# First version of a raw-Bass two-layer directed-GCN kernel: graph pairs interleaved over four steps, rotating PSUM banks, hand-counted semaphores

A Trainium2 kernel in raw Bass, reviewed for correctness before it was run.

## The reference

~~~python
import numpy as np
import jax
import jax.numpy as jnp
def _softmax(x, axis=-1):
    return jax.nn.softmax(x, axis=axis)
def _gelu(x):
    return jax.nn.gelu(x, approximate=True)
def _silu(x):
    return jax.nn.silu(x)
def _sigmoid(x):
    return jax.nn.sigmoid(x)
def _layernorm(x, axis=-1, eps=1e-05):
    m = jnp.mean(x, axis=axis, keepdims=True)
    v = jnp.var(x, axis=axis, keepdims=True)
    return (x - m) / jnp.sqrt(v + eps)
def _scatter_add(tgt, idx, src, axis=0):
    return tgt.at[idx].add(src)
def _segment_sum(src, seg, n):
    return jax.ops.segment_sum(src, seg, n)
kernel_name = 'mk_adj_preln_d1_adj_r2_6f2ef9'
def setup_inputs(seed: int=0):
    np.random.seed(seed)
    _w = jnp.asarray
    def _rec_inputs():
        import jax
        import jax.numpy as jnp
        _gk = jax.random.key(seed)
        x = -0.0001538 + 1 * jax.random.normal(jax.random.fold_in(_gk, 1), (16, 512, 384), jnp.float32)
        _a = jax.random.bernoulli(jax.random.fold_in(_gk, 2), 0.015625, (16, 512, 512))
        _af = _a.astype(jnp.float32)
        adj = _af
        return (x, adj)
    x, adj = _rec_inputs()
    def _L0_gnn_setup():
        import jax, jax.numpy as jnp
        import numpy as np
        LN_EPS = 1e-12
        def _digcn_forward(hidden_state, adjacency_matrix, Wl, bl, Ws, bs, Wr, br, ln_w, ln_b):
            B, S, D = hidden_state.shape
            temper = jnp.asarray(D, jnp.float32) ** 0.5
            i = jnp.arange(S)
            upper = (i[None, :] > i[:, None]).astype(hidden_state.dtype)
            lower = (i[None, :] < i[:, None]).astype(hidden_state.dtype)
            def layer(h, params):
                wl, b_l, ws, b_s, wr, b_r, g, beta = params
                u = jnp.einsum('bid,bjd->bij', h, h) / temper
                a = jax.nn.softmax(u, axis=-1)
                delta = a * adjacency_matrix
                attn = delta / (jnp.sum(delta, axis=-1, keepdims=True) + 1e-10)
                hl = h @ wl.T + b_l
                hs = h @ ws.T + b_s
                hr = h @ wr.T + b_r
                diag_a = jnp.diagonal(attn, axis1=1, axis2=2)
                ctx = jnp.einsum('bij,bjd->bid', attn * upper, hl) + diag_a[..., None] * hs + jnp.einsum('bij,bjd->bid', attn * lower, hr)
                mean = ctx.mean(-1, keepdims=True)
                var = ctx.var(-1, keepdims=True)
                o = (ctx - mean) / jnp.sqrt(var + LN_EPS) * g + beta
                return (jax.nn.relu(o), None)
            out, _ = jax.lax.scan(layer, hidden_state, (Wl, bl, Ws, bs, Wr, br, ln_w, ln_b))
            return out
        key = jax.random.key(seed)
        ks = jax.random.split(key, 6)
        B, S, D, L = (8, 512, 384, 2)
        scale = (1.0 / D) ** 0.5
        hidden_state = jax.random.normal(ks[0], (B, S, D), jnp.float32)
        adjacency_matrix = (jax.random.uniform(ks[1], (B, S, S)) < 0.05).astype(jnp.float32)
        Wl = jax.random.normal(ks[2], (L, D, D), jnp.float32) * scale
        Ws = jax.random.normal(ks[3], (L, D, D), jnp.float32) * scale
        Wr = jax.random.normal(ks[4], (L, D, D), jnp.float32) * scale
        bl = jnp.zeros((L, D), jnp.float32)
        bs = jnp.zeros((L, D), jnp.float32)
        br = jnp.zeros((L, D), jnp.float32)
        ln_w = jnp.ones((L, D), jnp.float32)
        ln_b = jnp.zeros((L, D), jnp.float32)
        return dict(hidden_state=hidden_state, adjacency_matrix=adjacency_matrix, Wl=Wl, bl=bl, Ws=Ws, bs=bs, Wr=Wr, br=br, ln_w=ln_w, ln_b=ln_b)
    _L0_gnn_all = _L0_gnn_setup()
    _L0_gnn_in = {k: v for k, v in _L0_gnn_all.items() if k in ('Wl', 'bl', 'Ws', 'bs', 'Wr', 'br', 'ln_w', 'ln_b')}
    del _L0_gnn_all
    return {'x': x, 'adj': adj, 'L0_gnn_Wl': _L0_gnn_in['Wl'], 'L0_gnn_bl': _L0_gnn_in['bl'], 'L0_gnn_Ws': _L0_gnn_in['Ws'], 'L0_gnn_bs': _L0_gnn_in['bs'], 'L0_gnn_Wr': _L0_gnn_in['Wr'], 'L0_gnn_br': _L0_gnn_in['br'], 'L0_gnn_ln_w': _L0_gnn_in['ln_w'], 'L0_gnn_ln_b': _L0_gnn_in['ln_b']}
def reference(x, adj, L0_gnn_Wl, L0_gnn_bl, L0_gnn_Ws, L0_gnn_bs, L0_gnn_Wr, L0_gnn_br, L0_gnn_ln_w, L0_gnn_ln_b):
    import jax
    import jax.numpy as jnp
    def _L0_gnn_ref(hidden_state, adjacency_matrix, Wl, bl, Ws, bs, Wr, br, ln_w, ln_b):
        import jax, jax.numpy as jnp
        import numpy as np
        LN_EPS = 1e-12
        def _digcn_forward(hidden_state, adjacency_matrix, Wl, bl, Ws, bs, Wr, br, ln_w, ln_b):
            B, S, D = hidden_state.shape
            temper = jnp.asarray(D, jnp.float32) ** 0.5
            i = jnp.arange(S)
            upper = (i[None, :] > i[:, None]).astype(hidden_state.dtype)
            lower = (i[None, :] < i[:, None]).astype(hidden_state.dtype)
            def layer(h, params):
                wl, b_l, ws, b_s, wr, b_r, g, beta = params
                u = jnp.einsum('bid,bjd->bij', h, h) / temper
                a = jax.nn.softmax(u, axis=-1)
                delta = a * adjacency_matrix
                attn = delta / (jnp.sum(delta, axis=-1, keepdims=True) + 1e-10)
                hl = h @ wl.T + b_l
                hs = h @ ws.T + b_s
                hr = h @ wr.T + b_r
                diag_a = jnp.diagonal(attn, axis1=1, axis2=2)
                ctx = jnp.einsum('bij,bjd->bid', attn * upper, hl) + diag_a[..., None] * hs + jnp.einsum('bij,bjd->bid', attn * lower, hr)
                mean = ctx.mean(-1, keepdims=True)
                var = ctx.var(-1, keepdims=True)
                o = (ctx - mean) / jnp.sqrt(var + LN_EPS) * g + beta
                return (jax.nn.relu(o), None)
            out, _ = jax.lax.scan(layer, hidden_state, (Wl, bl, Ws, bs, Wr, br, ln_w, ln_b))
            return out
        return _digcn_forward(hidden_state, adjacency_matrix, Wl, bl, Ws, bs, Wr, br, ln_w, ln_b)
    h = jnp.maximum(_layernorm(x, axis=-1), 0.0)
    x = x + _L0_gnn_ref(h, adj, L0_gnn_Wl, L0_gnn_bl, L0_gnn_Ws, L0_gnn_bs, L0_gnn_Wr, L0_gnn_br, L0_gnn_ln_w, L0_gnn_ln_b)
    return x
_drawn_inputs = setup_inputs
def setup_inputs(seed=0):
    import zlib
    import numpy as np
    out = dict(_drawn_inputs(seed))
    spreads = {'L0_gnn_bl': (0.0, 0.1),
     'L0_gnn_bs': (0.0, 0.581),
     'L0_gnn_br': (0.0, 0.1),
     'L0_gnn_ln_w': (1.0, 0.2),
     'L0_gnn_ln_b': (0.0, 0.1)}
    factors = {}
    for name, (base, spread) in spreads.items():
        noise = np.random.default_rng([zlib.crc32(name.encode()), seed]).standard_normal(out[name].shape)
        drawn = base * np.exp(spread * noise) if base else spread * noise
        out[name] = jnp.asarray(drawn.astype(out[name].dtype))
    for name, factor in factors.items():
        out[name] = (out[name] * factor).astype(out[name].dtype)
    return out
~~~

## The kernel

A first version; none has passed the check yet.

The kernel runs layer norm, ReLU and two attention-GCN layers with a residual for 16 graphs. Two graphs are in flight per trip, so one graph's projections, scores and transposes overlap the other's layer-norm tail. Matmuls use float32r high and low parts to keep near-fp32 accuracy, and the score matrix is computed only in its upper blocks and mirrored by PE transposes. Four score banks and four rotating banks carry all PE output, with closed-form semaphore counts per trip, step and unit. The last pair is peeled from the loop so that it prefetches nothing.

~~~python
from contextlib import ExitStack
import concourse.bass as bass
from concourse import mybir
F32 = mybir.dt.float32
F32R = mybir.dt.float32r
ALU = mybir.AluOpType
ACT = mybir.ActivationFunctionType
P = 128
def build_digcn(nc, x, adj, wl_t, bl, ws_t, bs, wr_t, br, ln_w, ln_b, out):
    n_graphs, n_rows, dim = x.shape
    layers = wl_t.shape[0]
    pairs = n_graphs // 2
    TILES = n_rows // P
    KB = dim // P
    scale = 1.0 / float(dim) ** 0.5
    STEPS = 2 * layers
    assert (TILES, layers) == (4, 2)
    def unit_p(t, proj):
        return 3 * t + proj
    def unit_t(db):
        return 3 * TILES + db
    C_ORDER = [("E", 0), ("E", 1), ("C", 0), ("E", 2), ("C", 1), ("E", 3), ("C", 2), ("C", 3)]
    def unit_e(i):
        return 3 * TILES + KB + C_ORDER.index(("E", i))
    def unit_c(i):
        return 3 * TILES + KB + C_ORDER.index(("C", i))
    UNITS = 3 * TILES + KB + len(C_ORDER)
    ROT = 4
    assert (UNITS * STEPS) % ROT == 0
    CREDIT = 8
    FREED0 = CREDIT + KB
    off_at = [0, 3 * P, 5 * P]
    ctx = ExitStack()
    with ctx:
        def sb(name, shape, dt=F32):
            return ctx.enter_context(nc.sbuf_tensor(name, shape, dt))
        def sem(name):
            return ctx.enter_context(nc.semaphore(name))
        ident = sb("ident", [P, P])
        tri = sb("tri", [P, 2, P])
        minus_half = sb("minus_half", [P, TILES])
        minus_one = sb("minus_one", [P, TILES])
        w_hi = sb("w_hi", [P, layers, KB, 3 * dim], F32R)
        w_lo = sb("w_lo", [P, layers, KB, 3 * dim], F32R)
        w_stage = sb("w_stage", [P, 3 * dim])
        bias = sb("bias", [P, layers, 3, dim])
        gamma = sb("gamma", [P, layers, dim])
        beta = sb("beta", [P, layers, dim])
        x_sb = [sb(f"x_{g}", [P, TILES, dim]) for g in "ab"]
        adj_sb = [sb(f"adj_{g}", [P, TILES, n_rows]) for g in "ab"]
        h = sb("h", [P, TILES, dim])
        ht_hi = sb("ht_hi", [P, 2, KB, n_rows], F32R)
        ht_lo = sb("ht_lo", [P, 2, KB, n_rows], F32R)
        u_off = sb("u_off", [P, 6 * P])
        e_sb = sb("e_sb", [P, TILES, n_rows])
        proj = sb("proj", [P, 2, 2 * dim])
        hw_hi = sb("hw_hi", [P, TILES, 2 * dim], F32R)
        hw_lo = sb("hw_lo", [P, TILES, 2 * dim], F32R)
        hs = sb("hs", [P, TILES, dim])
        et_hi = sb("et_hi", [P, 2, n_rows], F32R)
        et_lo = sb("et_lo", [P, 2, n_rows], F32R)
        dg = sb("dg", [P, 2, 2, 2, P], F32R)
        z = sb("z", [P, TILES, dim])
        diag_junk = sb("diag_junk", [P, TILES, P])
        neg_max = sb("neg_max", [P, TILES])
        z_sum = sb("z_sum", [P, TILES])
        e_sum = sb("e_sum", [P, TILES])
        e_diag = sb("e_diag", [P, TILES])
        den = sb("den", [P, TILES])
        recip = sb("recip", [P, TILES])
        recip_sq = sb("recip_sq", [P, TILES])
        neg_recip = sb("neg_recip", [P, TILES])
        stats = sb("stats", [P, TILES, 6])
        mv = sb("mv", [P, TILES, 2])
        var_eps = sb("var_eps", [P, TILES])
        rstd = sb("rstd", [P, TILES])
        ln_scale = sb("ln_scale", [P, TILES])
        neg_scale = sb("neg_scale", [P, TILES])
        ln_shift = sb("ln_shift", [P, TILES])
        x_stats = sb("x_stats", [P, TILES, 6])
        x_mv = sb("x_mv", [P, TILES, 2])
        x_var_eps = sb("x_var_eps", [P, TILES])
        x_rstd = sb("x_rstd", [P, TILES])
        x_neg_rstd = sb("x_neg_rstd", [P, TILES])
        x_shift = sb("x_shift", [P, TILES])
        u_ps = [ctx.enter_context(nc.psum_tensor(f"u_ps{t}", [P, n_rows], F32)) for t in range(TILES)]
        rot_ps = [ctx.enter_context(nc.psum_tensor(f"rot_ps{t}", [P, n_rows], F32)) for t in range(ROT)]
        u_raw = sem("u_raw")
        u_full = sem("u_full")
        unit_ready = sem("unit_ready")
        off_copied = sem("off_copied")
        exp_done = sem("exp_done")
        hw_hi_done = sem("hw_hi_done")
        hw_lo_done = sem("hw_lo_done")
        h_done = sem("h_done")
        ht_hi_done = sem("ht_hi_done")
        et_hi_done = sem("et_hi_done")
        z_done = sem("z_done")
        max_done = sem("max_done")
        masked = sem("masked")
        diag_done = sem("diag_done")
        recip_done = sem("recip_done")
        bank_freed = sem("bank_freed")
        stats_done = sem("stats_done")
        aggr_done = sem("aggr_done")
        var_done = sem("var_done")
        final_done = sem("final_done")
        dg_done = sem("dg_done")
        coef_chain = sem("coef_chain")
        gamma_done = sem("gamma_done")
        affine_done = sem("affine_done")
        x_stats_done = sem("x_stats_done")
        x_chain = sem("x_chain")
        x_loaded = [sem(f"x_loaded_{g}") for g in "ab"]
        adj_loaded = [sem(f"adj_loaded_{g}") for g in "ab"]
        out_stored = sem("out_stored")
        consts = sem("consts")
        vec_loaded = sem("vec_loaded")
        w_loaded = [sem("w_loaded_even"), sem("w_loaded_odd")]
        w_hi_done = sem("w_hi_done")
        w_lo0_done = sem("w_lo0_done")
        w_lo1_done = sem("w_lo1_done")
        XS = 2 * TILES + 1
        def bank(s, unit):
            return rot_ps[(UNITS * s + unit) % ROT]
        def value(per_step, it, s, count):
            return it * (STEPS * per_step) + (per_step * s + count)
        def ready(it, s, unit):
            return value(UNITS, it, s, KB + unit + 1)
        def freed(it, s, unit):
            return value(UNITS, it, s, FREED0 + unit + 1)
        def all_pairs(eng, body):
            if pairs > 1:
                with eng.Fori(0, pairs - 1) as it:
                    body(it, False)
            body(pairs - 1, True)
        def rows(dram, graph):
            return dram[graph].rearrange("(t p) n -> p t n", p=P)
        w_parts = [wl_t, wr_t, ws_t]
        chunks = [(layer, kb) for layer in range(layers) for kb in range(KB)]
        z_flat = z[:, :, :].rearrange("p t n -> p (t n)")
        w_stages = [w_stage[:, :], z_flat[:, 0:3 * dim]]
        block = ctx.enter_context(nc.Block())
        @block.sync
        def _(sp):
            def load_w(c):
                layer, kb = chunks[c]
                for n, part in enumerate(w_parts):
                    sp.dma_start(w_stages[c % 2][:, n * dim:(n + 1) * dim],
                                 part[layer, kb * P:(kb + 1) * P, :]).then_inc(w_loaded[c % 2], 16)
            sp.dma_start(x_sb[0][:, :, :], rows(x, 0)).then_inc(x_loaded[0], 16)
            load_w(0)
            load_w(1)
            sp.dma_start(adj_sb[0][:, :, :], rows(adj, 0)).then_inc(adj_loaded[0], 16)
            for tile, vec in ((bias[:, :, 0, :], bl), (bias[:, :, 1, :], br), (bias[:, :, 2, :], bs),
                              (gamma[:, :, :], ln_w), (beta[:, :, :], ln_b)):
                sp.dma_start(tile, vec.partition_broadcast(P)).then_inc(vec_loaded, 16)
            sp.dma_start(x_sb[1][:, :, :], rows(x, 1)).then_inc(x_loaded[1], 16)
            for c in range(2, len(chunks)):
                if c - 2 < KB:
                    sp.wait_ge(w_lo0_done, c - 1)
                else:
                    sp.wait_ge(w_lo1_done, c - 1 - KB)
                load_w(c)
            sp.dma_start(adj_sb[1][:, :, :], rows(adj, 1)).then_inc(adj_loaded[1], 16)
            def pair(it, last):
                for g in range(2):
                    s = 2 + g
                    if not last:
                        sp.wait_ge(masked, value(TILES, it, s, TILES))
                        sp.dma_start(adj_sb[g][:, :, :], rows(adj, it * 2 + (2 + g))).then_inc(adj_loaded[g], 16)
                    sp.wait_ge(final_done, it * (2 * TILES) + TILES * (g + 1))
                    sp.dma_start(rows(out, it * 2 + g), z[:, :, :]).then_inc(out_stored, 16)
                    if not last:
                        sp.dma_start(x_sb[g][:, :, :], rows(x, it * 2 + (2 + g))).then_inc(x_loaded[g], 16)
            all_pairs(sp, pair)
            sp.wait_ge(out_stored, 16 * n_graphs)
        @block.tensor
        def _(pe):
            def products(dst, pairs_of_operands, first=True, last=True):
                n = len(pairs_of_operands)
                for m, (a_hi, a_lo, b_hi, b_lo) in enumerate(pairs_of_operands):
                    pe.matmul(dst, a_hi, b_hi, start=first and m == 0, stop=False)
                    pe.matmul(dst, a_hi, b_lo, start=False, stop=False)
                    done = pe.matmul(dst, a_lo, b_hi, start=False, stop=last and m == n - 1)
                return done
            def transpose_h(s, db):
                for t in range(TILES):
                    done = pe.transpose(bank(s, unit_t(db))[:, t * P:(t + 1) * P],
                                        h[:, t, db * P:(db + 1) * P], ident[:, :])
                done.then_inc(unit_ready, 1)
            pe.wait_ge(consts, 6)
            pe.wait_ge(h_done, TILES)
            for db in range(KB):
                for t in range(TILES):
                    done = pe.transpose(rot_ps[(db - KB) % ROT][:, t * P:(t + 1) * P],
                                        h[:, t, db * P:(db + 1) * P], ident[:, :])
                done.then_inc(unit_ready, 1)
            pe.wait_ge(bank_freed, FREED0)
            def step(it, s, last):
                cur, layer = s % 2, s // 2
                a_t = [ht_hi[:, cur], ht_lo[:, cur]]
                def project(t, n):
                    pe.wait_ge(bank_freed, freed(it, s, unit_p(t, n) - ROT))
                    lo, hi = t * P, (t + 1) * P
                    cols = slice(n * dim, (n + 1) * dim)
                    products(bank(s, unit_p(t, n))[:, 0:dim],
                             [(a_t[0][:, kb, lo:hi], a_t[1][:, kb, lo:hi],
                               w_hi[:, layer, kb, cols], w_lo[:, layer, kb, cols])
                              for kb in range(KB)]).then_inc(unit_ready, 1)
                pe.wait_ge(exp_done, value(TILES, it, s, 0))
                pe.wait_ge(bank_freed, value(UNITS, it, s, FREED0 + unit_t(KB - 1) + 1 - UNITS))
                for t in range(TILES):
                    lo, hi = t * P, (t + 1) * P
                    products(u_ps[t][:, lo:n_rows],
                             [(a_t[0][:, kb, lo:hi], a_t[1][:, kb, lo:hi],
                               a_t[0][:, kb, lo:n_rows], a_t[1][:, kb, lo:n_rows])
                              for kb in range(KB)]).then_inc(u_raw, 1)
                if s == 0:
                    pe.wait_ge(w_lo0_done, KB)
                if s == 2:
                    pe.wait_ge(w_lo1_done, KB)
                project(0, 0)
                project(0, 1)
                for t in range(1, TILES):
                    pe.wait_ge(off_copied, value(3, it, s, min(t + 1, 3)))
                    for above in range(t):
                        at = off_at[above] + (t - above - 1) * P
                        done = pe.transpose(u_ps[t][:, above * P:(above + 1) * P],
                                            u_off[:, at:at + P], ident[:, :])
                    done.then_inc(u_full, 1)
                for t in range(TILES):
                    for n in range(3):
                        if (t, n) not in ((0, 0), (0, 1)):
                            project(t, n)
                if not (last and s == STEPS - 1):
                    pe.wait_ge(h_done, value(TILES, it, s, 2 * TILES))
                    for db in range(KB):
                        pe.wait_ge(bank_freed, freed(it, s, unit_t(db) - ROT))
                        transpose_h(s, db)
                for kind, i in C_ORDER:
                    if kind == "E":
                        pe.wait_ge(masked, value(TILES, it, s, i + 1))
                        pe.wait_ge(bank_freed, freed(it, s, unit_e(i) - ROT))
                        for j in range(TILES):
                            done = pe.transpose(bank(s, unit_e(i))[:, j * P:(j + 1) * P],
                                                e_sb[:, i, j * P:(j + 1) * P], ident[:, :])
                        done.then_inc(unit_ready, 1)
                        continue
                    if i == 0:
                        pe.wait_ge(hw_lo_done, value(TILES, it, s, TILES))
                    pe.wait_ge(bank_freed, freed(it, s, unit_e(i)))
                    dst = bank(s, unit_c(i))[:, 0:dim]
                    off_diagonal = [(et_hi[:, i % 2, j * P:(j + 1) * P], et_lo[:, i % 2, j * P:(j + 1) * P],
                                     hw_hi[:, j, (j < i) * dim:((j < i) + 1) * dim],
                                     hw_lo[:, j, (j < i) * dim:((j < i) + 1) * dim])
                                    for j in range(TILES) if j != i]
                    products(dst, off_diagonal, last=False)
                    pe.wait_ge(dg_done, value(2 * TILES, it, s, 2 * (i + 1)))
                    diagonal = [(dg[:, i % 2, 0, n, :], dg[:, i % 2, 1, n, :],
                                 hw_hi[:, i, n * dim:(n + 1) * dim], hw_lo[:, i, n * dim:(n + 1) * dim])
                                for n in range(2)]
                    products(dst, diagonal, first=False).then_inc(unit_ready, 1)
            all_pairs(pe, lambda it, last: [step(it, s, last) for s in range(STEPS)])
        @block.scalar
        def _(act):
            def x_norm(count, g):
                act.wait_ge(x_chain, count * 3)
                for t in range(TILES):
                    act.activation(h[:, t, :], x_sb[g][:, t, :], ACT.Relu, bias=x_shift[:, t:t + 1],
                                   scale=x_rstd[:, t:t + 1]).then_inc(h_done, 1)
            def split_ht(parity, banks):
                for db, (src, count, _) in enumerate(banks):
                    act.wait_ge(unit_ready, count)
                    act.activation(ht_hi[:, parity, db, :], src, ACT.Copy).then_inc(ht_hi_done, 1)
            x_norm(1, 0)
            split_ht(0, [(rot_ps[(db - KB) % ROT][:, :], db + 1, None) for db in range(KB)])
            for c, (layer, kb) in enumerate(chunks):
                act.wait_ge(w_loaded[c % 2], 48 * (c // 2 + 1))
                act.activation(w_hi[:, layer, kb, :], w_stages[c % 2], ACT.Copy).then_inc(w_hi_done, 1)
            def step(it, s, last):
                layer = s // 2
                def copy_off(t):
                    act.wait_ge(u_raw, value(TILES, it, s, t + 1))
                    width = (TILES - 1 - t) * P
                    act.activation(u_off[:, off_at[t]:off_at[t] + width], u_ps[t][:, (t + 1) * P:n_rows],
                                   ACT.Copy).then_inc(off_copied, 1)
                def exp(t):
                    act.wait_ge(max_done, value(TILES, it, s, t + 1))
                    act.activation(e_sb[:, t, :], u_ps[t][:, :], ACT.Exp, bias=neg_max[:, t:t + 1],
                                   scale=scale, accum_out=z_sum[:, t:t + 1]).then_inc(exp_done, 1)
                copy_off(0)
                copy_off(1)
                exp(0)
                copy_off(2)
                for t in range(1, TILES):
                    exp(t)
                for t in range(TILES):
                    act.wait_ge(bank_freed, freed(it, s, unit_p(t, 1)))
                    act.activation(hw_hi[:, t, :], proj[:, t % 2, :], ACT.Copy).then_inc(hw_hi_done, 1)
                if s in (1, 2):
                    for t in range(TILES):
                        act.wait_ge(affine_done, value(TILES, it, s, t + 1 - TILES))
                        act.activation(h[:, t, :], z[:, t, :], ACT.Relu).then_inc(h_done, 1)
                elif s == 0:
                    x_norm(it * 2 + 2, 1)
                elif not last:
                    x_norm(it * 2 + 3, 0)
                if not (last and s == STEPS - 1):
                    split_ht(1 - s % 2, [(bank(s, unit_t(db))[:, :], ready(it, s, unit_t(db)), None)
                                         for db in range(KB)])
                for i in range(TILES):
                    act.wait_ge(unit_ready, ready(it, s, unit_e(i)))
                    act.activation(et_hi[:, i % 2, :], bank(s, unit_e(i))[:, :], ACT.Copy).then_inc(et_hi_done, 1)
                if s in (0, 3):
                    act.wait_ge(out_stored, it * 32 + 16 * (s == 3))
                else:
                    act.wait_ge(h_done, value(TILES, it, s, 2 * TILES))
                act.wait_ge(coef_chain, value(4, it, s, 4))
                for t in range(TILES):
                    act.activation(z[:, t, :], hs[:, t, :], ACT.Identity, bias=ln_shift[:, t:t + 1],
                                   scale=ln_scale[:, t:t + 1]).then_inc(z_done, 1)
            all_pairs(act, lambda it, last: [step(it, s, last) for s in range(STEPS)])
        @block.vector
        def _(dve):
            def x_statistics(count, g):
                base = (count - 1) * XS
                for t in range(TILES):
                    dve.bn_stats(x_stats[:, t, :], x_sb[g][:, t, :]).then_inc(x_stats_done, 1)
                for t in range(TILES):
                    dve.wait_ge(x_stats_done, base + (t + 1))
                    dve.bn_aggr(x_mv[:, t, :], x_stats[:, t, :]).then_inc(x_stats_done, 1)
                dve.wait_ge(x_stats_done, base + 2 * TILES)
                dve.tensor_scalar(x_var_eps[:, :], x_mv[:, :, 1], 1e-5, None, ALU.add).then_inc(x_stats_done, 1)
            def low_part(dst, src, hi):
                dve.tensor_tensor(dst, src, hi.bitcast(F32), ALU.subtract).then_inc(bank_freed, 1)
            def split_ht(parity, banks):
                for db, (src, count) in enumerate(banks):
                    dve.wait_ge(ht_hi_done, count)
                    low_part(ht_lo[:, parity, db, :], src, ht_hi[:, parity, db, :])
            dve.memset(diag_junk[:, :, :], 0.0).then_inc(bank_freed, CREDIT)
            dve.wait_ge(x_loaded[0], 16)
            x_statistics(1, 0)
            split_ht(0, [(rot_ps[(db - KB) % ROT][:, :], db + 1) for db in range(KB)])
            for c in range(KB):
                dve.wait_ge(w_hi_done, c + 1)
                dve.tensor_tensor(w_lo[:, 0, c, :], w_stages[c % 2], w_hi[:, 0, c, :].bitcast(F32),
                                  ALU.subtract).then_inc(w_lo0_done, 1)
            dve.wait_ge(consts, 6)
            dve.wait_ge(vec_loaded, 5 * 16)
            dve.wait_ge(bank_freed, CREDIT)
            def step(it, s, last):
                g, layer = s % 2, s // 2
                def row_max(t):
                    if t == 0:
                        dve.wait_ge(off_copied, value(3, it, s, 1))
                    else:
                        dve.wait_ge(u_full, value(3, it, s, t))
                    dve.tensor_scalar(e_sb[:, t, :], u_ps[t][:, :], -scale, None, ALU.mult, ALU.min,
                                      accum_out=neg_max[:, t:t + 1]).then_inc(max_done, 1)
                def mask(t):
                    if t == 0:
                        dve.wait_ge(adj_loaded[g], it * 16 + 16)
                    dve.wait_ge(exp_done, value(TILES, it, s, t + 1))
                    dve.scalar_tensor_tensor(out=e_sb[:, t, :], in0=e_sb[:, t, :], scalar=1.0,
                                             in1=adj_sb[g][:, t, :], op0=ALU.mult, op1=ALU.mult,
                                             accum_out=e_sum[:, t:t + 1]).then_inc(masked, 1)
                def project(t, n):
                    dve.wait_ge(unit_ready, ready(it, s, unit_p(t, n)))
                    if n == 2:
                        if t == 0:
                            dve.wait_ge(z_done, value(TILES, it, s, 0))
                        dst = hs[:, t, :]
                    else:
                        if n == 0:
                            dve.wait_ge(hw_lo_done, value(TILES, it, s, max(0, t - 1)))
                        dst = proj[:, t % 2, n * dim:(n + 1) * dim]
                    dve.tensor_tensor(dst, bank(s, unit_p(t, n))[:, 0:dim], bias[:, layer, n, :],
                                      ALU.add).then_inc(bank_freed, 1)
                def diagonal(t):
                    dve.wait_ge(masked, value(TILES, it, s, t + 1))
                    dve.scalar_tensor_tensor(out=diag_junk[:, t, :], in0=e_sb[:, t, t * P:(t + 1) * P],
                                             scalar=1.0, in1=ident[:, :], op0=ALU.mult, op1=ALU.mult,
                                             accum_out=e_diag[:, t:t + 1]).then_inc(diag_done, 1)
                row_max(0)
                mask(0)
                project(0, 0)
                project(0, 1)
                for t in range(1, TILES):
                    row_max(t)
                project(0, 2)
                mask(1)
                project(1, 0)
                mask(2)
                project(1, 1)
                mask(3)
                project(1, 2)
                for t in range(TILES):
                    diagonal(t)
                for n in range(3):
                    project(2, n)
                dve.wait_ge(masked, value(TILES, it, s, TILES))
                dve.scalar_tensor_tensor(out=den[:, :], in0=z_sum[:, :], scalar=1e-10, in1=e_sum[:, :],
                                         op0=ALU.mult, op1=ALU.add).then_inc(recip_done, 1)
                dve.wait_ge(recip_done, value(4, it, s, 1))
                dve.reciprocal(recip[:, :], den[:, :]).then_inc(recip_done, 1)
                dve.wait_ge(recip_done, value(4, it, s, 2))
                dve.tensor_tensor(recip_sq[:, :], recip[:, :], recip[:, :], ALU.mult).then_inc(recip_done, 1)
                dve.tensor_scalar(neg_recip[:, :], recip[:, :], -1.0, None, ALU.mult).then_inc(recip_done, 1)
                if s == 0:
                    dve.wait_ge(x_loaded[1], it * 16 + 16)
                    x_statistics(it * 2 + 2, 1)
                elif s == 3 and not last:
                    dve.wait_ge(x_loaded[0], it * 16 + 32)
                    x_statistics(it * 2 + 3, 0)
                for n in range(3):
                    project(3, n)
                if not (last and s == STEPS - 1):
                    split_ht(1 - s % 2, [(bank(s, unit_t(db))[:, :], value(KB, it, s, KB + db + 1))
                                         for db in range(KB)])
                for kind, i in C_ORDER:
                    if kind == "E":
                        dve.wait_ge(et_hi_done, value(TILES, it, s, i + 1))
                        low_part(et_lo[:, i % 2, :], bank(s, unit_e(i))[:, :], et_hi[:, i % 2, :])
                        continue
                    if i == 0:
                        dve.wait_ge(diag_done, value(TILES, it, s, TILES))
                    dve.wait_ge(unit_ready, ready(it, s, unit_c(i)))
                    dve.scalar_tensor_tensor(out=hs[:, i, :], in0=hs[:, i, :], scalar=e_diag[:, i:i + 1],
                                             in1=bank(s, unit_c(i))[:, 0:dim], op0=ALU.mult,
                                             op1=ALU.add).then_inc(bank_freed, 1)
                    dve.wait_ge(bank_freed, freed(it, s, unit_c(i)))
                    dve.bn_stats(stats[:, i, :], hs[:, i, :]).then_inc(stats_done, 1)
                    dve.wait_ge(stats_done, value(TILES, it, s, i + 1))
                    dve.bn_aggr(mv[:, i, :], stats[:, i, :]).then_inc(aggr_done, 1)
                    dve.wait_ge(aggr_done, value(TILES, it, s, i + 1))
                    if i == 0:
                        dve.wait_ge(recip_done, value(4, it, s, 4))
                    dve.tensor_scalar(var_eps[:, i:i + 1], mv[:, i, 1:2], recip_sq[:, i:i + 1], 1e-12,
                                      ALU.mult, ALU.add).then_inc(var_done, 1)
                if layer == 1:
                    for t in range(TILES):
                        dve.wait_ge(affine_done, value(TILES, it, s, t + 1))
                        dve.scalar_tensor_tensor(out=z[:, t, :], in0=z[:, t, :], scalar=0.0,
                                                 in1=x_sb[g][:, t, :], op0=ALU.max,
                                                 op1=ALU.add).then_inc(final_done, 1)
            all_pairs(dve, lambda it, last: [step(it, s, last) for s in range(STEPS)])
        @block.gpsimd
        def _(pool):
            pool.memset(ident[:, :], 0.0).then_inc(consts, 1)
            pool.memset(tri[:, :, :], 1.0).then_inc(consts, 1)
            pool.memset(minus_half[:, :], -0.5).then_inc(consts, 1)
            pool.wait_ge(consts, 3)
            pool.affine_select(out=ident[:, :], in_=ident[:, :], compare_op=ALU.not_equal, fill=1.0,
                               base=0, pattern=[[-1, P]], channel_multiplier=1).then_inc(consts, 1)
            pool.affine_select(out=tri[:, 0, :], in_=tri[:, 0, :], compare_op=ALU.is_gt, fill=0.0,
                               base=0, pattern=[[-1, P]], channel_multiplier=1).then_inc(consts, 1)
            pool.affine_select(out=tri[:, 1, :], in_=tri[:, 1, :], compare_op=ALU.is_gt, fill=0.0,
                               base=0, pattern=[[1, P]], channel_multiplier=-1).then_inc(consts, 1)
            pool.memset(minus_one[:, :], -1.0).then_inc(consts, 1)
            pool.wait_ge(consts, 7)
            def x_coefficients(count):
                base = (count - 1) * 3
                pool.wait_ge(x_stats_done, count * XS)
                pool.tensor_tensor(x_rstd[:, :], x_var_eps[:, :], minus_half[:, :], ALU.pow).then_inc(x_chain, 1)
                pool.wait_ge(x_chain, base + 1)
                pool.tensor_tensor(x_neg_rstd[:, :], x_rstd[:, :], minus_one[:, :], ALU.mult).then_inc(x_chain, 1)
                pool.wait_ge(x_chain, base + 2)
                pool.tensor_tensor(x_shift[:, :], x_neg_rstd[:, :], x_mv[:, :, 0], ALU.mult).then_inc(x_chain, 1)
            x_coefficients(1)
            for c in range(KB, 2 * KB):
                pool.wait_ge(w_hi_done, c + 1)
                pool.tensor_tensor(w_lo[:, 1, c - KB, :], w_stages[c % 2],
                                   w_hi[:, 1, c - KB, :].bitcast(F32), ALU.subtract).then_inc(w_lo1_done, 1)
            pool.wait_ge(vec_loaded, 5 * 16)
            def step(it, s, last):
                layer = s // 2
                for t in range(TILES):
                    if t == TILES - 1:
                        if s == 0:
                            x_coefficients(it * 2 + 2)
                        elif s == 3 and not last:
                            x_coefficients(it * 2 + 3)
                    pool.wait_ge(hw_hi_done, value(TILES, it, s, t + 1))
                    pool.tensor_tensor(hw_lo[:, t, :], proj[:, t % 2, :], hw_hi[:, t, :].bitcast(F32),
                                       ALU.subtract).then_inc(hw_lo_done, 1)
                for i in range(TILES):
                    for part, src in enumerate((et_hi, et_lo)):
                        if part == 0:
                            pool.wait_ge(et_hi_done, value(TILES, it, s, i + 1))
                        else:
                            pool.wait_ge(bank_freed, freed(it, s, unit_e(i)))
                        block_t = src[:, i % 2, i * P:(i + 1) * P].bitcast(F32)
                        pool.tensor_tensor(dg[:, i % 2, part, :, :], block_t.unsqueeze(1).to_broadcast([P, 2, P]),
                                           tri[:, :, :], ALU.mult).then_inc(dg_done, 1)
                pool.wait_ge(var_done, value(TILES, it, s, TILES))
                pool.tensor_tensor(rstd[:, :], var_eps[:, :], minus_half[:, :], ALU.pow).then_inc(coef_chain, 1)
                pool.wait_ge(coef_chain, value(4, it, s, 1))
                pool.tensor_tensor(neg_scale[:, :], rstd[:, :], neg_recip[:, :], ALU.mult).then_inc(coef_chain, 1)
                pool.tensor_tensor(ln_scale[:, :], rstd[:, :], recip[:, :], ALU.mult).then_inc(coef_chain, 1)
                pool.wait_ge(coef_chain, value(4, it, s, 2))
                pool.tensor_tensor(ln_shift[:, :], neg_scale[:, :], mv[:, :, 0], ALU.mult).then_inc(coef_chain, 1)
                for t in range(TILES):
                    pool.wait_ge(z_done, value(TILES, it, s, t + 1))
                    pool.tensor_tensor(z[:, t, :], z[:, t, :], gamma[:, layer, :], ALU.mult).then_inc(gamma_done, 1)
                    pool.wait_ge(gamma_done, value(TILES, it, s, t + 1))
                    pool.tensor_tensor(z[:, t, :], z[:, t, :], beta[:, layer, :], ALU.add).then_inc(affine_done, 1)
            all_pairs(pool, lambda it, last: [step(it, s, last) for s in range(STEPS)])
def kernel(x, adj, L0_gnn_Wl, L0_gnn_bl, L0_gnn_Ws, L0_gnn_bs, L0_gnn_Wr, L0_gnn_br, L0_gnn_ln_w, L0_gnn_ln_b):
    import numpy as np
    import concourse.bacc as bacc
    from concourse.bass_utils import run_bass_kernel_spmd
    nc = bacc.Bacc("TRN2", target_bir_lowering=False, num_devices=1)
    data = {
        "x": x, "adj": adj,
        "wl_t": np.transpose(L0_gnn_Wl, (0, 2, 1)), "bl": L0_gnn_bl,
        "ws_t": np.transpose(L0_gnn_Ws, (0, 2, 1)), "bs": L0_gnn_bs,
        "wr_t": np.transpose(L0_gnn_Wr, (0, 2, 1)), "br": L0_gnn_br,
        "ln_w": L0_gnn_ln_w, "ln_b": L0_gnn_ln_b,
    }
    arrays, args = {}, {}
    for name, value in data.items():
        a = np.ascontiguousarray(value)
        arrays[f"{name}_dram"] = a
        args[name] = nc.dram_tensor(f"{name}_dram", a.shape, mybir.dt.from_np(a.dtype), kind="ExternalInput").ap()
    args["out"] = nc.dram_tensor("out_dram", x.shape, F32, kind="ExternalOutput").ap()
    build_digcn(nc, **args)
    result = run_bass_kernel_spmd(nc, [arrays], core_ids=[0])
    return result.results[0]["out_dram"]
~~~

## The check

The check is the build for the chip, then a run in the instruction-level simulator with its race detector on. The run must end, and the outputs must be finite and agree with the reference within bounds. The ways it can end:

A. it passes
B. a data race: two accesses to the same memory (SBUF, PSUM or DRAM) that nothing orders, a PSUM bank conflict among them
C. a semaphore race: a wait that different increments can meet, or an increment or clear that is not ordered with a wait and can change what the wait sees
D. deadlock or hang: instructions wait on each other for ever, whether the build finds the cycle, the simulator stops, or the run times out
E. NaN or inf turns up in an output or on the way
F. wrong values: finite, but they differ from the reference by more than the check allows
G. a read of memory that was never written or still holds another tile's data, or an access out of bounds
H. the build refuses the kernel: no space, an operand or instruction that the hardware rules do not allow, or a check of the builder such as low-precision accumulation
I. the chip stops the program with an error

## The review, before the run

**Rotating banks and their counts (highest risk).** `unit_ready` is raised only by PE and `bank_freed` only by DVE, both in unit order. The order is 12 projections (0–11), 3 h-transposes (12–14), then E0 E1 C0 E2 C1 E3 C2 C3 (15–22), so `UNITS` is 23 and a trip is 92. The prelude gives `unit_ready` 3 and `bank_freed` 8+3=11, which match the `KB` and `FREED0` offsets. In every full step the counts close. C units wait for `freed(it, s, unit_e(i))`, which is always at least the needed unit−4.

**The peeled last step.** On PE, units 12–14 sit under `if not (last and s == STEPS - 1):`. The ACT and DVE `split_ht` calls sit under the same condition, and there is no else branch. `ready` and `freed` do not know about the skip. Take it=7, s=3:
- `unit_ready` after the projections is 3+644+69+12 = 728. E0 waits for `freed` of unit 11, which is 736 and is met, so E0 raises it to 729.
- ACT waits for `ready(7,3,15)` = 644+69+3+16 = 732 before `et_hi[0]`. This needs three more increments.
- PE at E1 waits for `freed(7,3,12)` = 644+69+11+13 = 737, while `bank_freed` is 11+644+69+12 = 736.
- DVE and Pool wait for `et_hi_done` ≥ 125, and it stands at 124.
- SP waits for `final_done` ≥ 64.

Nothing outside this ring raises any of these semaphores. The skipped units leave both counters three short for good.

**Other places checked, found safe.**
- u_ps: PE reuses it after `exp_done` of the whole previous step. Mirror transposes into bank t wait for `off_copied` min(t+1,3), so ACT has left that bank. `row_max` waits for `off_copied` or `u_full`.
- E and T banks: ACT reads, then DVE reads after `et_hi_done` or `ht_hi_done`, so the two never collide.
- et and dg parity: E2 follows C0 and E3 follows C1 in PE order. C waits for `dg_done` 2(i+1).
- ht parity: step s writes `1 - s % 2`, last read in step s−1.
- proj: DVE waits for `hw_lo_done` through t−2, and `hw_lo` implies `hw_hi`.
- hs: `project(0, 2)` waits for all earlier `z_done`.
- z: steps 0 and 3 wait for `out_stored` it·32 and it·32+16. Steps 1 and 2 wait for the h copies.
- z as odd weight stage: Pool finishes `w_lo1` before `coef_chain`, which gates the first z write.
- w_stage: `load_w(c)` waits for the low part of chunk c−2. Each three-DMA group is waited on as a full 48.
- x_sb and adj_sb: reloaded only after `final_done` or `masked`. No two DMAs overlap on one of their semaphores.
- Same-engine chains (bn_stats, bn_aggr, reciprocal, coefficients) each have a wait on the engine's own semaphore.
- Space: about 201 KiB of SBUF per partition and all 8 PSUM banks. Pool touches no PSUM, as the Trainium skill's PSUM page requires.
- Accumulation: only the first matmul of a group starts it. Mirror transposes use columns outside the finished products.
- Numerics: `den` = e_sum + 1e-10·z_sum matches the reference. An empty adjacency row gives hs=0, var=0 and a finite 1e6 rstd. The tri masks and the hl/hr choice have the right orientation.
- Uninitialised reads: every bank region read was written in that unit.

**Doubtful but minor.** The memset's increment of 8 on `bank_freed`, waits for 0, and float32r outputs from Pool could meet a builder rule.

**Least trusted place.** The `if not (last and s == STEPS - 1):` guard on PE, against counts that assume 23 units in every step.

Chances: A 3%, B 3%, C 1%, D 86%, E 1%, F 1%, G 1%, H 3%, I 1%.

Forecast: D.

## The result

The version deadlocked.

~~~text
DeadlockException: Deadlock detected!
simulate(): machine quiescent with 31 timeline(s) still parked — deadlock:
  core 0 I-147: parked on SemWait { wait: SyncWait { sync_type: semaphore, id: 119, ant_name: Some("final_done"), wait_mode: sem_ge_imm, wait_value: Some(64), wait_reg: None }, receive_overhead_ns: 0 }
  core 0 I-2546: parked on DeviceAcquire { device: Engine { engine: PE, component: WAIT_STAGE }, role: OTHER, parts: DeviceParts { mask: 65535, mode: 0 } }
  core 0 I-2546: parked on SemWait { wait: SyncWait { sync_type: semaphore, id: 115, ant_name: Some("bank_freed"), wait_mode: sem_ge_imm, wait_value: Some(737), wait_reg: None }, receive_overhead_ns: 29 }
  core 0 I-2547: parked on DeviceAcquire { device: Engine { engine: PE, component: WAIT_STAGE }, role: OTHER, parts: DeviceParts { mask: 65535, mode: 0 } }
  core 0 I-2548: parked on DeviceAcquire { device: Engine { engine: PE, component: WAIT_STAGE }, role: OTHER, parts: DeviceParts { mask: 65535, mode: 0 } }
  core 0 I-2549: parked on DeviceAcquire { device: Engine { engine: PE, component: WAIT_STAGE }, role: OTHER, parts: DeviceParts { mask: 65535, mode: 0 } }
  core 0 I-2551: parked on DeviceAcquire { device: Engine { engine: PE, component: WAIT_STAGE }, role: OTHER, parts: DeviceParts { mask: 65535, mode: 0 } }
  core 0 I-3141: parked on SemWait { wait: SyncWait { sync_type: semaphore, id: 102, ant_name: Some("unit_ready"), wait_mode: sem_ge_imm, wait_value: Some(732), wait_reg: None }, receive_overhead_ns: 8 }
  core 0 I-3143: parked on DeviceAcquire { device: Engine { engine: Activation, component: WAIT_STAGE }, role: OTHER, parts: DeviceParts { mask: 65535, mode: 0 } }
  core 0 I-3145: parked on DeviceAcquire { device: Engine { engine: Activation, component: WAIT_STAGE }, role: OTHER, parts: DeviceParts { mask: 65535, mode: 0 } }
  core 0 I-3147: parked on DeviceAcquire { device: Engine { engine: Activation, component: WAIT_STAGE }, role: OTHER, parts: DeviceParts { mask: 65535, mode: 0 } }
  core 0 I-3149: parked on DeviceAcquire { device: Engine { engine: Activation, component: WAIT_STAGE }, role: OTHER, parts: DeviceParts { mask: 65535, mode: 0 } }
  core 0 I-4324: parked on SemWait { wait: SyncWait { sync_type: semaphore, id: 109, ant_name: Some("et_hi_done"), wait_mode: sem_ge_imm, wait_value: Some(125), wait_reg: None }, receive_overhead_ns: 7 }
  core 0 I-4326: parked on DeviceAcquire { device: Engine { engine: DVE, component: WAIT_STAGE }, role: OTHER, parts: DeviceParts { mask: 65535, mode: 0 } }
[cut]
~~~

## The repair

A later version passed the same check. Against the failing version:

~~~diff
--- before.py
+++ after.py
@@ -20,10 +20,10 @@
     def unit_t(db):
         return 3 * TILES + db
     C_ORDER = [("E", 0), ("E", 1), ("C", 0), ("E", 2), ("C", 1), ("E", 3), ("C", 2), ("C", 3)]
-    def unit_e(i):
-        return 3 * TILES + KB + C_ORDER.index(("E", i))
-    def unit_c(i):
-        return 3 * TILES + KB + C_ORDER.index(("C", i))
+    def unit_e(i, t_units):
+        return 3 * TILES + t_units + C_ORDER.index(("E", i))
+    def unit_c(i, t_units):
+        return 3 * TILES + t_units + C_ORDER.index(("C", i))
     UNITS = 3 * TILES + KB + len(C_ORDER)
     ROT = 4
     assert (UNITS * STEPS) % ROT == 0
@@ -198,6 +198,7 @@
                 done.then_inc(unit_ready, 1)
             pe.wait_ge(bank_freed, FREED0)
             def step(it, s, last):
+                t_units = 0 if last and s == STEPS - 1 else KB
                 cur, layer = s % 2, s // 2
                 a_t = [ht_hi[:, cur], ht_lo[:, cur]]
                 def project(t, n):
@@ -233,7 +234,7 @@
                     for n in range(3):
                         if (t, n) not in ((0, 0), (0, 1)):
                             project(t, n)
-                if not (last and s == STEPS - 1):
+                if t_units:
                     pe.wait_ge(h_done, value(TILES, it, s, 2 * TILES))
                     for db in range(KB):
                         pe.wait_ge(bank_freed, freed(it, s, unit_t(db) - ROT))
@@ -241,16 +242,16 @@
                 for kind, i in C_ORDER:
                     if kind == "E":
                         pe.wait_ge(masked, value(TILES, it, s, i + 1))
-                        pe.wait_ge(bank_freed, freed(it, s, unit_e(i) - ROT))
+                        pe.wait_ge(bank_freed, freed(it, s, unit_e(i, t_units) - ROT))
                         for j in range(TILES):
-                            done = pe.transpose(bank(s, unit_e(i))[:, j * P:(j + 1) * P],
+                            done = pe.transpose(bank(s, unit_e(i, t_units))[:, j * P:(j + 1) * P],
                                                 e_sb[:, i, j * P:(j + 1) * P], ident[:, :])
                         done.then_inc(unit_ready, 1)
                         continue
                     if i == 0:
                         pe.wait_ge(hw_lo_done, value(TILES, it, s, TILES))
-                    pe.wait_ge(bank_freed, freed(it, s, unit_e(i)))
-                    dst = bank(s, unit_c(i))[:, 0:dim]
+                    pe.wait_ge(bank_freed, freed(it, s, unit_e(i, t_units)))
+                    dst = bank(s, unit_c(i, t_units))[:, 0:dim]
                     off_diagonal = [(et_hi[:, i % 2, j * P:(j + 1) * P], et_lo[:, i % 2, j * P:(j + 1) * P],
                                      hw_hi[:, j, (j < i) * dim:((j < i) + 1) * dim],
                                      hw_lo[:, j, (j < i) * dim:((j < i) + 1) * dim])
@@ -279,6 +280,7 @@
                 act.wait_ge(w_loaded[c % 2], 48 * (c // 2 + 1))
                 act.activation(w_hi[:, layer, kb, :], w_stages[c % 2], ACT.Copy).then_inc(w_hi_done, 1)
             def step(it, s, last):
+                t_units = 0 if last and s == STEPS - 1 else KB
                 layer = s // 2
                 def copy_off(t):
                     act.wait_ge(u_raw, value(TILES, it, s, t + 1))
@@ -306,12 +308,12 @@
                     x_norm(it * 2 + 2, 1)
                 elif not last:
                     x_norm(it * 2 + 3, 0)
-                if not (last and s == STEPS - 1):
+                if t_units:
                     split_ht(1 - s % 2, [(bank(s, unit_t(db))[:, :], ready(it, s, unit_t(db)), None)
                                          for db in range(KB)])
                 for i in range(TILES):
-                    act.wait_ge(unit_ready, ready(it, s, unit_e(i)))
-                    act.activation(et_hi[:, i % 2, :], bank(s, unit_e(i))[:, :], ACT.Copy).then_inc(et_hi_done, 1)
+                    act.wait_ge(unit_ready, ready(it, s, unit_e(i, t_units)))
+                    act.activation(et_hi[:, i % 2, :], bank(s, unit_e(i, t_units))[:, :], ACT.Copy).then_inc(et_hi_done, 1)
                 if s in (0, 3):
                     act.wait_ge(out_stored, it * 32 + 16 * (s == 3))
                 else:
@@ -323,14 +325,13 @@
             all_pairs(act, lambda it, last: [step(it, s, last) for s in range(STEPS)])
         @block.vector
         def _(dve):
-            def x_statistics(count, g):
-                base = (count - 1) * XS
+            def x_statistics(g):
                 for t in range(TILES):
                     dve.bn_stats(x_stats[:, t, :], x_sb[g][:, t, :]).then_inc(x_stats_done, 1)
-                for t in range(TILES):
-                    dve.wait_ge(x_stats_done, base + (t + 1))
+            def x_variance(count):
+                for t in range(TILES):
                     dve.bn_aggr(x_mv[:, t, :], x_stats[:, t, :]).then_inc(x_stats_done, 1)
-                dve.wait_ge(x_stats_done, base + 2 * TILES)
+                dve.wait_ge(x_stats_done, (count - 1) * XS + 2 * TILES)
                 dve.tensor_scalar(x_var_eps[:, :], x_mv[:, :, 1], 1e-5, None, ALU.add).then_inc(x_stats_done, 1)
             def low_part(dst, src, hi):
                 dve.tensor_tensor(dst, src, hi.bitcast(F32), ALU.subtract).then_inc(bank_freed, 1)
@@ -340,7 +341,9 @@
                     low_part(ht_lo[:, parity, db, :], src, ht_hi[:, parity, db, :])
             dve.memset(diag_junk[:, :, :], 0.0).then_inc(bank_freed, CREDIT)
             dve.wait_ge(x_loaded[0], 16)
-            x_statistics(1, 0)
+            x_statistics(0)
+            dve.wait_ge(x_stats_done, TILES)
+            x_variance(1)
             split_ht(0, [(rot_ps[(db - KB) % ROT][:, :], db + 1) for db in range(KB)])
             for c in range(KB):
                 dve.wait_ge(w_hi_done, c + 1)
@@ -350,6 +353,7 @@
             dve.wait_ge(vec_loaded, 5 * 16)
             dve.wait_ge(bank_freed, CREDIT)
             def step(it, s, last):
+                t_units = 0 if last and s == STEPS - 1 else KB
                 g, layer = s % 2, s // 2
                 def row_max(t):
                     if t == 0:
@@ -406,36 +410,42 @@
                 dve.reciprocal(recip[:, :], den[:, :]).then_inc(recip_done, 1)
                 dve.wait_ge(recip_done, value(4, it, s, 2))
                 dve.tensor_tensor(recip_sq[:, :], recip[:, :], recip[:, :], ALU.mult).then_inc(recip_done, 1)
-                dve.tensor_scalar(neg_recip[:, :], recip[:, :], -1.0, None, ALU.mult).then_inc(recip_done, 1)
-                if s == 0:
-                    dve.wait_ge(x_loaded[1], it * 16 + 16)
-                    x_statistics(it * 2 + 2, 1)
-                elif s == 3 and not last:
-                    dve.wait_ge(x_loaded[0], it * 16 + 32)
-                    x_statistics(it * 2 + 3, 0)
-                for n in range(3):
-                    project(3, n)
-                if not (last and s == STEPS - 1):
+                count, x_from = {0: (it * 2 + 2, 1), 3: (it * 2 + 3, 0)}.get(s, (None, None))
+                if s == 3 and last:
+                    count = None
+                if count is not None:
+                    dve.wait_ge(x_loaded[x_from], it * 16 + (16 if s == 0 else 32))
+                    x_statistics(x_from)
+                project(3, 0)
+                if count is not None:
+                    dve.wait_ge(x_stats_done, (count - 1) * XS + TILES)
+                project(3, 1)
+                if count is not None:
+                    x_variance(count)
+                project(3, 2)
+                if t_units:
                     split_ht(1 - s % 2, [(bank(s, unit_t(db))[:, :], value(KB, it, s, KB + db + 1))
                                          for db in range(KB)])
                 for kind, i in C_ORDER:
                     if kind == "E":
                         dve.wait_ge(et_hi_done, value(TILES, it, s, i + 1))
-                        low_part(et_lo[:, i % 2, :], bank(s, unit_e(i))[:, :], et_hi[:, i % 2, :])
+                        low_part(et_lo[:, i % 2, :], bank(s, unit_e(i, t_units))[:, :], et_hi[:, i % 2, :])
                         continue
                     if i == 0:
                         dve.wait_ge(diag_done, value(TILES, it, s, TILES))
-                    dve.wait_ge(unit_ready, ready(it, s, unit_c(i)))
+                    dve.wait_ge(unit_ready, ready(it, s, unit_c(i, t_units)))
                     dve.scalar_tensor_tensor(out=hs[:, i, :], in0=hs[:, i, :], scalar=e_diag[:, i:i + 1],
-                                             in1=bank(s, unit_c(i))[:, 0:dim], op0=ALU.mult,
+                                             in1=bank(s, unit_c(i, t_units))[:, 0:dim], op0=ALU.mult,
                                              op1=ALU.add).then_inc(bank_freed, 1)
-                    dve.wait_ge(bank_freed, freed(it, s, unit_c(i)))
+                    dve.wait_ge(bank_freed, freed(it, s, unit_c(i, t_units)))
                     dve.bn_stats(stats[:, i, :], hs[:, i, :]).then_inc(stats_done, 1)
-                    dve.wait_ge(stats_done, value(TILES, it, s, i + 1))
+                dve.wait_ge(stats_done, value(TILES, it, s, TILES))
+                dve.tensor_scalar(neg_recip[:, :], recip[:, :], -1.0, None, ALU.mult).then_inc(recip_done, 1)
+                for i in range(TILES):
                     dve.bn_aggr(mv[:, i, :], stats[:, i, :]).then_inc(aggr_done, 1)
+                dve.wait_ge(recip_done, value(4, it, s, 4))
+                for i in range(TILES):
                     dve.wait_ge(aggr_done, value(TILES, it, s, i + 1))
-                    if i == 0:
-                        dve.wait_ge(recip_done, value(4, it, s, 4))
                     dve.tensor_scalar(var_eps[:, i:i + 1], mv[:, i, 1:2], recip_sq[:, i:i + 1], 1e-12,
                                       ALU.mult, ALU.add).then_inc(var_done, 1)
                 if layer == 1:
@@ -474,22 +484,22 @@
                                    w_hi[:, 1, c - KB, :].bitcast(F32), ALU.subtract).then_inc(w_lo1_done, 1)
             pool.wait_ge(vec_loaded, 5 * 16)
             def step(it, s, last):
+                t_units = 0 if last and s == STEPS - 1 else KB
                 layer = s // 2
                 for t in range(TILES):
-                    if t == TILES - 1:
-                        if s == 0:
-                            x_coefficients(it * 2 + 2)
-                        elif s == 3 and not last:
-                            x_coefficients(it * 2 + 3)
                     pool.wait_ge(hw_hi_done, value(TILES, it, s, t + 1))
                     pool.tensor_tensor(hw_lo[:, t, :], proj[:, t % 2, :], hw_hi[:, t, :].bitcast(F32),
                                        ALU.subtract).then_inc(hw_lo_done, 1)
+                if s == 0:
+                    x_coefficients(it * 2 + 2)
+                elif s == 3 and not last:
+                    x_coefficients(it * 2 + 3)
                 for i in range(TILES):
                     for part, src in enumerate((et_hi, et_lo)):
                         if part == 0:
                             pool.wait_ge(et_hi_done, value(TILES, it, s, i + 1))
                         else:
-                            pool.wait_ge(bank_freed, freed(it, s, unit_e(i)))
+                            pool.wait_ge(bank_freed, freed(it, s, unit_e(i, t_units)))
                         block_t = src[:, i % 2, i * P:(i + 1) * P].bitcast(F32)
                         pool.tensor_tensor(dg[:, i % 2, part, :, :], block_t.unsqueeze(1).to_broadcast([P, 2, P]),
                                            tri[:, :, :], ALU.mult).then_inc(dg_done, 1)
~~~

## Why

**The fault.** PE, ACT and DVE all put the three h-transpose units (12 to 14) under `if not (last and s == STEPS - 1):`, so the last step of the last pair never runs them. The unit numbers do not follow. `return 3 * TILES + KB + C_ORDER.index(("E", i))` and its `unit_c` twin always add `KB`, and `ready` and `freed` turn those numbers into semaphore values.

**Arithmetic.** There are 16 graphs, so 8 pairs. A step has 23 units and a trip has 92. The failing step is it=7, s=3, with a base of 644+69 = 713. After its 12 projections:
- `unit_ready` is 3+713+12 = 728.
- `bank_freed` is 8+3+713+12 = 736.

**Events, in code order.**
- PE, E0: the wait is `freed` of unit 11, which is 736 and is met. The transposes raise `unit_ready` to 729.
- PE, E1: the wait is `freed` of unit 12, 713+11+13 = 737. PE parks one short, as the tool prints.
- ACT, first `et_hi` copy: `ready` of unit 15 is 713+3+16 = 732. It stands at 729, so ACT parks.
- DVE, E0: `et_hi_done` must reach 112+12+1 = 125 and stands at 124.
- SP: `final_done` must reach 64 and stands at 60.

In PE's order E0 comes before E1, and E0 is done. The increment that would make 737 is DVE's `low_part` for E0. That waits for ACT's E0 copy, which waits for 732. Only PE can raise `unit_ready`, and PE is parked at E1. All four printed wait values match this step. SP waits on the outcome and is not part of the ring.

**The repair.** Each compute engine's step gains `t_units = 0 if last and s == STEPS - 1 else KB`. `unit_e` and `unit_c` take `t_units` in place of `KB`, and every call passes it. In the last step E0 becomes unit 12:
- ACT's wait for its first `et_hi` copy is 713+3+13 = 729, exactly what E0 gives.
- PE's wait at E1 is `freed` of unit 9, 713+11+10 = 734, already reached.

The bank index comes from the same number, so the rotation also runs on without a gap. By the arithmetic this removes the ring, since the counts now match the units that run. These lines fake no increment and drop no wait. `if t_units:` is the old condition under another name.

**Unrelated lines.** These hunks do not change how the two short counters are counted:
- the split of `x_statistics` and `x_variance`, and their places among the `project(3, ...)` calls;
- the later `neg_recip`;
- the regrouped `bn_aggr` and `var_eps` loops;
- Pool's `x_coefficients` moved after the `hw_lo` loop.

They keep the per-step counts: `recip_done` still gets four per step and `x_stats_done` nine per statistic. They look like reordering to shorten stalls on DVE and Pool, but no run shows that.

**Not settled.** No run of the `t_units` lines alone is shown, so the evidence does not show whether the other hunks were also needed for the pass. The tool's list is cut, and Pool's parked line is not shown. By the code Pool also waits for `et_hi_done` 125.

## On a chip

Yes, by the code: the same waits ask for counts that no engine will ever produce, so a chip would stop in the last step as well. The Trainium skill's "Debugging Trainium Hangs" page names an unsatisfiable set of semaphore waits as a usual cause of a kernel hang. No run on a chip is shown.

## The review in hindsight

The review was right, and named the parked waits with the very numbers the tool printed: 737 on `bank_freed`, 732 on `unit_ready`, 125 on `et_hi_done` and 64 on `final_done`. The deciding step was to leave the steady state, where it had found that "In every full step the counts close", and to put it=7, s=3 through `ready` and `freed`. There it noted that "`ready` and `freed` do not know about the skip", and that the guard has no else branch to make up the increments.

It also did not stop at the first unmet wait. It checked that E0 passes at 736 and that PE parks only at E1, and then that nothing outside the ring raises any of the semaphores. That separates a true deadlock from a late increment.

The run bears out its claim about full steps as far as it goes: the printed waits belong to the last step, and each engine shown comes to its own only after all its waits of the earlier steps. Its other findings, such as space and numerics, are not contradicted by the run. The failing run stopped before its end, so it does not confirm the numerics.

## What to carry to other kernels

When waits are computed by a closed formula of trip, step and unit, check every conditional that skips a unit against the waits that come after it: where a later wait counts the skipped unit, the formula must change with the skip or the increments must still be supplied. Work the formula through with real numbers for the peeled first and last trips, not only for a steady trip. Where the same skip is written on several engines, their agreement with one another does not show that the counts are right: compare each with the count that the waits expect.
